# A change to a kernel

A Trainium2 kernel in raw Bass for eight cores. Each change is traced through the code before it is run; then its result is given, and at the end why.

## The inputs

From the reference program:

~~~python
kernel_name = 'mk_seq_postln_d1_jaxref_1024_683f3a'
def setup_inputs(seed: int = 0):
    np.random.seed(seed)
    _w = jnp.asarray
    def _L0_attn_setup():
        import jax, jax.numpy as jnp
        import numpy as np
        DIM = 1024
        NUM_HEADS = 16
        NUM_KV_HEADS = 2
        HEAD_DIM = DIM // NUM_HEADS
        REPEATS = NUM_HEADS // NUM_KV_HEADS
        WINDOW = 256
        HALF = WINDOW // 2
        BATCH, SEQ = (2, 2048)
        key = jax.random.key(seed)
        ks = jax.random.split(key, 9)
        sc = 1.0 / np.sqrt(DIM)
        return {'x': jax.random.normal(ks[0], (BATCH, SEQ, DIM), jnp.float32), 'Wq': jax.random.normal(ks[1], (DIM, NUM_HEADS * HEAD_DIM), jnp.float32) * sc, 'bq': jax.random.normal(ks[2], (NUM_HEADS * HEAD_DIM,), jnp.float32) * 0.01, 'Wk': jax.random.normal(ks[3], (DIM, NUM_KV_HEADS * HEAD_DIM), jnp.float32) * sc, 'bk': jax.random.normal(ks[4], (NUM_KV_HEADS * HEAD_DIM,), jnp.float32) * 0.01, 'Wv': jax.random.normal(ks[5], (DIM, NUM_KV_HEADS * HEAD_DIM), jnp.float32) * sc, 'bv': jax.random.normal(ks[6], (NUM_KV_HEADS * HEAD_DIM,), jnp.float32) * 0.01, 'Wo': jax.random.normal(ks[7], (DIM, DIM), jnp.float32) * sc, 'bo': jax.random.normal(ks[8], (DIM,), jnp.float32) * 0.01}
    _L0_attn_in = _L0_attn_setup()
    def _L0_ffn_setup():
        import jax, jax.numpy as jnp
        import numpy as np
        DIM = 1024
        def _reference_tuple_inner(x, W_r, W_k, W_v, mu_r, mu_k):
            B, T, C = x.shape
            x_prev = jnp.concatenate([jnp.zeros((B, 1, C), x.dtype), x[:, :-1, :]], axis=1)
            xr = mu_r * x + (1.0 - mu_r) * x_prev
            xk = mu_k * x + (1.0 - mu_k) * x_prev
            r = jax.nn.sigmoid(jnp.einsum('btc,dc->btd', xr, W_r))
            k = jnp.einsum('btc,dc->btd', xk, W_k)
            k_act = jnp.square(jax.nn.relu(k))
            out = r * jnp.einsum('btc,dc->btd', k_act, W_v)
            new_state = x[:, -1, :]
            return (out, new_state)
        key = jax.random.key(seed)
        ks = jax.random.split(key, 6)
        B, T, C = (8, 2048, DIM)
        x = jax.random.normal(ks[0], (B, T, C), dtype=jnp.float32)
        s = 1.0 / np.sqrt(C)
        W_r = jax.random.uniform(ks[1], (C, C), jnp.float32, -s, s)
        W_k = jax.random.uniform(ks[2], (C, C), jnp.float32, -s, s)
        W_v = jax.random.uniform(ks[3], (C, C), jnp.float32, -s, s)
        mu_r = jax.random.uniform(ks[4], (C,), jnp.float32)
        mu_k = jax.random.uniform(ks[5], (C,), jnp.float32)
        return {'x': x, 'W_r': W_r, 'W_k': W_k, 'W_v': W_v, 'mu_r': mu_r, 'mu_k': mu_k}
    _L0_ffn_in = _L0_ffn_setup()
    _d = {
        "L0_attn_x": _L0_attn_in["x"],
        "L0_attn_Wq": _L0_attn_in["Wq"],
        "L0_attn_bq": _L0_attn_in["bq"],
        "L0_attn_Wk": _L0_attn_in["Wk"],
        "L0_attn_bk": _L0_attn_in["bk"],
        "L0_attn_Wv": _L0_attn_in["Wv"],
        "L0_attn_bv": _L0_attn_in["bv"],
        "L0_attn_Wo": _L0_attn_in["Wo"],
        "L0_attn_bo": _L0_attn_in["bo"],
        "L0_ffn_W_r": _L0_ffn_in["W_r"],
        "L0_ffn_W_k": _L0_ffn_in["W_k"],
        "L0_ffn_W_v": _L0_ffn_in["W_v"],
        "L0_ffn_mu_r": _L0_ffn_in["mu_r"],
        "L0_ffn_mu_k": _L0_ffn_in["mu_k"],
    }
    _x0 = _d["L0_attn_x"]
    _d["L0_attn_x"] = jax.random.normal(jax.random.fold_in(jax.random.key(seed), 1), (4, 4096, 1024), dtype=_x0.dtype)
    del _x0
    return _d
~~~

## The kernel

This version passes the check below. Parts that the changes do not touch are left out, as marked.

~~~python
import numpy as np
import concourse.bass as bass
import concourse.mybir as mybir
from concourse.bass_utils import run_bass_kernel_spmd
from contextlib import ExitStack
F32 = mybir.dt.float32
BF16 = mybir.dt.bfloat16
AF = mybir.ActivationFunctionType
ALU = mybir.AluOpType
D = 1024
KC = 8
B_ = 4
S = 4096
T = 2048
NT = 16
NR = NT + 1
XC = 2368
XO = (0, 448, 960, 1472, 1984)
XW = (448, 512, 512, 512, 384)
VT = (4, 4, 4, 4, 3)
TP = 6
QLO = (191, 0, 0, 0, 0)
QHI = (448, 512, 512, 512, 256)
KB = 320
HSTEP = 16
NSTEP = 8 * NT + 1
HROW = 2
NH = 4
F0 = 59
MIX_SLOTS = ((49, 51, 59, 1), (81, 83, 91, 1), (113, 115, 123, 1), (144, 145, 149, 2))
BIG = 1.0e30
def pos(t, i):
    n = 8 * t + i
    return n + (n >= HSTEP)
def step(n):
    if n == HSTEP:
        return None
    return divmod(n - (n > HSTEP), 8)
def row_tile(a):
    return a if a < HROW else a - 1
def q_group(t):
    return 0 if t < 2 else 1 + (t - 2) // 4
def key_group(t):
    return (t + 3) // 4
def o_slot(a):
    if a <= HROW:
        return (20, 23, 28)[a]
    return pos(row_tile(a), 7) + 8
def zx_slot(a):
    return 13 + 2 * a if a < 2 else o_slot(a - 2) + 5
def av_slot(t, half):
    return pos(t, 4 * half + 3) + 5
TPS = sorted([(pos(t, i) + 3, t, i) for t in range(TP) for i in range(8)]
             + [(HSTEP + 3, None, 0)], key=lambda x: x[0])
TP_INDEX = {(t, i): k for k, (_, t, i) in enumerate(TPS)}
TP_AT = {}
for _n, _t, _i in TPS:
    TP_AT.setdefault(_n, []).append((_t, _i))
AV = sorted([(av_slot(t, h), t, h) for t in range(NT) for h in range(2)] + [(HSTEP + 6, None, 0)],
            key=lambda x: x[0])
AV_INDEX = {(t, h): k for k, (_, t, h) in enumerate(AV)}
AV_AT = {}
for _n, _t, _h in AV:
    AV_AT.setdefault(_n, []).append((_t, _h))
def row_last_av(a):
    return AV_INDEX[(None, 0)] if a == HROW else AV_INDEX[(row_tile(a), 1)]
def row_first_av(a):
    return AV_INDEX[(None, 0)] if a == HROW else AV_INDEX[(row_tile(a), 0)]
def plan_units():
    units, slots = [], {}
    def put(n, u):
        slots.setdefault(n, []).append(len(units))
        units.append(u)
# ... lines 74 to 103 left out
    assert not early
    return units, slots, n
UNITS, SLOT, NUNIT = plan_units()
INDEX = {u: k for k, u in enumerate(UNITS)}
UNIT_SLOT = {k: n for n, us in SLOT.items() for k in us}
NSLOT = NUNIT + 8
BY_ACT = "Kqkr"
ACT_COUNT, DVE_COUNT = [], []
for _u in UNITS:
    ACT_COUNT.append((ACT_COUNT[-1] if ACT_COUNT else 0) + (_u[0] in BY_ACT))
    DVE_COUNT.append((DVE_COUNT[-1] if DVE_COUNT else 0) + (_u[0] not in BY_ACT))
def slot_of(u):
    return UNIT_SLOT[INDEX[u]]
def mix_plan():
    at = {}
    for h, (d, xk, xr, rate) in enumerate(MIX_SLOTS):
        for c in range(2):
            at.setdefault(d + c // rate, []).append(("d", h, c))
        for c in range(8):
            at.setdefault(xk + c // rate, []).append(("xk", h, c))
            at.setdefault(xr + c // rate, []).append(("xr", h, c))
        at.setdefault(prev_slot(h), []).append(("prev", h, 0))
    return at
def prev_slot(h):
    _, _, xr, rate = MIX_SLOTS[h]
    return xr + 8 // rate
MIX = mix_plan()
def y_slot(a):
    n = o_slot(a) + 5
    t = row_tile(a)
    if a > HROW and t >= 4:
        n = max(n, prev_slot(t // 4 - 1) + 1 + t % 4)
    return n
def build_nc():
    nc = bass.Bass("TRN2", target_bir_lowering=False)
    st = ExitStack()
    def dram(name, shape, kind="ExternalInput"):
        return nc.dram_tensor(name, shape, F32, kind=kind)
    def sb(name, shape, dt=BF16):
        return st.enter_context(nc.sbuf_tensor(name, shape, dt))
    def sem(name):
        return st.enter_context(nc.semaphore(name))
# ... lines 146 to 163 left out
    w16o = sb("w16o", [128, KC, D])
    w16r = sb("w16r", [128, KC, D])
    w16kf = sb("w16kf", [128, KC, D])
    w16vf = sb("w16vf", [128, KC, D])
    qy = sb("qy", [128, NT, 8, 128])
# ... lines 169 to 175 left out
    ao = sb("ao", [128, 2, 8, 128])
# ... lines 177 to 179 left out
    zb = sb("zb", [128, 2, D], F32)
    junk = sb("junk", [128, D])
    bo16 = sb("bo16", [1, D])
    ones1 = sb("ones1", [1, 128])
# ... lines 184 to 190 left out
    rall = sb("rall", [128, 2, 16], F32)
    shal = sb("shal", [128, 2], F32)
    st1 = sb("st1", [128, 2, 12], F32)
    st2 = sb("st2", [128, 2, 12], F32)
    mhalf = sb("mhalf", [128, 1], F32)
    psc = st.enter_context(nc.psum_tensor("psc", [128, 4, 512], F32))
    po = st.enter_context(nc.psum_tensor("po", [128, 2, 256], F32))
    ptp = st.enter_context(nc.psum_tensor("ptp", [128, 1024], BF16))
    pm = st.enter_context(nc.psum_tensor("pm", [128, 2, 512], F32))
    def xt(g, kc, lo, hi):
        return bufx[:, g % 2, kc * XW[g] + lo:kc * XW[g] + hi]
    w16k = early[:, 0:1024].rearrange("p (a b) -> p a b", b=128)
    w16v = early[:, 1024:2048].rearrange("p (a b) -> p a b", b=128)
    q0 = early[:, 2048:2048 + 8 * 257].rearrange("p (a b) -> p a b", b=257)
    dif = early[:, 0:4096].rearrange("p (a b) -> p a b", b=512)
    xk = bufx[:, 1, :].rearrange("p (a b) -> p a b", b=512)
    xr = bufx[:, 0, :].rearrange("p (a b) -> p a b", b=512)
    kact = bufq[:, 0:4, :].rearrange("p a (b c) -> p (a b) c", c=512)
    th = [bufq[:, 4 + 2 * h:6 + 2 * h, :].bitcast(F32).rearrange("p a b -> p (a b)") for h in range(2)]
    bq_s, bk_s = cols[:, 0:8], cols[:, 8:9]
    m_lo, m_hi = cols[:, 10:11], cols[:, 11:12]
    mur_s, muk_s = cols[:, 12:20], cols[:, 20:28]
    d_cols, d_mask, d_ident, d_bo = sem("d_cols"), sem("d_mask"), sem("d_ident"), sem("d_bo")
    d_wk, d_wv, d_wo = sem("d_wk"), sem("d_wv"), sem("d_wo")
    d_wr, d_wkf, d_wvf = sem("d_wr"), sem("d_wkf"), sem("d_wvf")
    d_wq = [sem("d_wq%d" % j) for j in range(8)]
# ... lines 217 to 219 left out
    d_out = [sem("d_out%d" % j) for j in range(2)]
    d_pt = [sem("d_pt%d" % j) for j in range(4)]
    d_bv = sem("d_bv")
    d_yT = [sem("d_yT%d" % j) for j in range(4)]
    d_yh = sem("d_yh")
    s_qk, s_mm, s_av, s_tp, s_c = sem("s_qk"), sem("s_mm"), sem("s_av"), sem("s_tp"), sem("s_c")
    s_cst, s_mx, s_rc, s_nm = sem("s_cst"), sem("s_mx"), sem("s_rc"), sem("s_nm")
    s_rch, s_nmh, s_qh = sem("s_rch"), sem("s_nmh"), sem("s_qh")
    s_te = sem("s_te")
    s_ed, s_z2, s_pc, s_d, s_mix = sem("s_ed"), sem("s_z2"), sem("s_pc"), sem("s_d"), sem("s_mix")
    s_ex, s_ea, s_ao, s_sq1 = sem("s_ex"), sem("s_ea"), sem("s_ao"), sem("s_sq1")
    s_y, s_ka, s_sq2, s_o = sem("s_y"), sem("s_ka"), sem("s_sq2"), sem("s_o")
    s_p, s_ln1, s_ln2 = sem("s_p"), sem("s_ln1"), sem("s_ln2")
    def tensor(e):
        def masked(n, x, g, s, kind):
            edges = psc[64 * s:64 * s + 64, 2 * (n % 2) + x, 0:KB] \
                .rearrange("p (c w) -> p c w", w=64)[:, 0:5:4, :]
            return e.matmul(edges, ident[64 * g:64 * g + 64, 64 * g:64 * g + 64], mask[64 * g:64 * g + 64, kind, :, :],
                            start=False, stop=True, tile_position=(64 * g, 64 * s), skip_group_check=True)
        def scores(n):
            if n >= 2:
                e.wait_ge(s_ex, n - 1)
            if n == HSTEP:
                e.wait_ge(s_qh, 1)
# ... lines 244 to 247 left out
                for g in range(2):
                    mm = masked(n, 0, g, g, 1)
                mm.then_inc(s_qk, 1)
                return
            t, i = step(n)
            if i == 0:
                e.wait_ge(s_ea, ACT_COUNT[INDEX[("K", key_group(t), 0)]])
            if t in (0, 2, 6, 10, 14):
                e.wait_ge(s_ea, ACT_COUNT[INDEX[("q", q_group(t), i)]])
            for x in range(2):
                for g in range(2):
# ... lines 259 to 266 left out
                                  start=True, stop=False, tile_position=(64 * g, 64 * s),
                                  skip_group_check=True)
            for x in range(2):
                for g in range(2):
                    mm = masked(n, x, g, g ^ x, 0)
            mm.then_inc(s_qk, 1)
        def unit(u):
            kind, a, b = UNITS[u]
            bank = u % 2
            if u >= 2:
                if UNITS[u - 2][0] in BY_ACT:
                    e.wait_ge(s_ea, ACT_COUNT[u - 2])
                else:
                    e.wait_ge(s_ed, DVE_COUNT[u - 2])
            if kind == "K":
                if a >= 1:
                    e.wait_ge(d_xt[a], 64)
                else:
                    e.wait_ge(d_wk, 16)
                for kc in range(KC):
                    if a == 0 and kc % 2 == 0:
                        e.wait_ge(d_x0[kc // 2], 16)
                    mm = e.matmul(pm[:, bank, 0:XW[a]], w16k[:, kc, :], xt(a, kc, 0, XW[a]),
                                  start=(kc == 0), stop=(kc == KC - 1))
            elif kind == "V":
                if a == 0:
                    e.wait_ge(d_wv, 16)
                    for kc in range(KC):
                        e.matmul(pm[64:128, bank, 0:128], xt(0, kc, 0, 64), w16v[:, kc, :],
                                 start=(kc == 0), stop=(kc == KC - 1), tile_position=(0, 64))
                for j in range(a == 0, VT[a]):
                    lo = 128 * j - 64 * (a == 0)
                    for kc in range(KC):
                        mm = e.matmul(pm[:, bank, 128 * j:128 * j + 128], xt(a, kc, lo, lo + 128),
                                      w16v[:, kc, :], start=(kc == 0), stop=(kc == KC - 1))
            elif kind == "q":
                if a == 0:
                    e.wait_ge(d_wq[b], 16)
                for kc in range(KC):
                    mm = e.matmul(pm[:, bank, 0:QHI[a] - QLO[a]],
                                  bufq[:, b, 128 * kc:128 * kc + 128],
                                  xt(a, kc, QLO[a], QHI[a]),
                                  start=(kc == 0), stop=(kc == KC - 1))
            elif kind == "o":
                if b == 0:
                    e.wait_ge(s_ao, row_last_av(a) + 1)
                if a == 0 and b == 0:
                    e.wait_ge(d_wo, 128)
                    e.wait_ge(d_bo, 16)
                    e.wait_ge(s_cst, 1)
                for kc in range(KC):
                    e.matmul(pm[:, bank, :], ao[:, a % 2, kc, :], w16o[:, kc, 512 * b:512 * b + 512],
                             start=(kc == 0), stop=False)
                mm = e.matmul(pm[:, bank, :], ones1[:, :], bo16[:, 512 * b:512 * b + 512],
                              start=False, stop=True)
            elif kind == "k":
                if a == 0 and b == 0:
                    e.wait_ge(d_wkf, 128)
                for kc in range(KC):
                    if b == 0:
                        e.wait_ge(s_mix, 16 * a + kc + 1)
                    mm = e.matmul(pm[:, bank, :], w16kf[:, kc, 128 * b:128 * b + 128], xk[:, kc, :],
                                  start=(kc == 0), stop=(kc == KC - 1))
            elif kind == "r":
                h, t = divmod(a, 4)
                if a == 0 and b == 0:
                    e.wait_ge(d_wr, 128)
                if t == 0 and b == 0:
                    e.wait_ge(s_mix, 16 * h + 16)
                for kc in range(KC):
                    mm = e.matmul(pm[:, bank, :], xr[:, kc, 128 * t:128 * t + 128],
                                  w16r[:, kc, 512 * b:512 * b + 512],
                                  start=(kc == 0), stop=(kc == KC - 1))
            else:
                h, t = divmod(a, 4)
                if t == 0 and b == 0:
                    e.wait_ge(s_ka, 8 * h + 8)
                if a == 0 and b == 0:
                    e.wait_ge(d_wvf, 128)
                for kc in range(KC):
                    mm = e.matmul(pm[:, bank, :], kact[:, kc, 128 * t:128 * t + 128],
                                  w16vf[:, kc, 512 * b:512 * b + 512],
                                  start=(kc == 0), stop=(kc == KC - 1))
            mm.then_inc(s_mm, 1)
        def p_chunks(t, i):
            k = TP_INDEX[(t, i)]
            if k >= 1:
                e.wait_ge(s_te, k)
            if t is None:
                e.wait_ge(s_nmh, 1)
            else:
                e.wait_ge(s_nm, 4 * t + i // 2 + 1)
            p = ph if t is None else p16[:, i, :]
            for c in range(3 if t is None else 5):
                mm = e.transpose(ptp[:, 128 * c:128 * c + 128], p[:, 128 * c:128 * c + 128], ident[:, :])
            mm.then_inc(s_tp, 1)
        def values(t, half):
            if AV_INDEX[(t, half)] >= 1:
                e.wait_ge(s_ao, AV_INDEX[(t, half)])
            if t < TP:
                e.wait_ge(s_te, TP_INDEX[(t, 4 * half + 3)] + 1)
            else:
                e.wait_ge(d_pt[2 * half], 16 * (t - TP + 1))
                e.wait_ge(d_pt[2 * half + 1], 16 * (t - TP + 1))
            if half == 0:
                e.wait_ge(s_ed, DVE_COUNT[INDEX[("V", min((t + 3) // 4, 4), 0)]])
            pairs = slice(4 * half, 4 * half + 4)
            for x in range(2):
                for k in range(2):
                    for g in range(2):
                        s = g ^ x
                        e.matmul(po[64 * g:64 * g + 64, x, :],
                                 v16[:, t + 1 + x + k, 64 * g:64 * g + 64],
                                 pt[:, pairs, 3 * x + k, 64 * s:64 * s + 64],
                                 start=(k == 0), stop=False,
                                 tile_position=(0, 64 * g), skip_group_check=True)
                if x == 1:
                    e.wait_ge(s_c, AV_INDEX[(t, half)] + (AV_INDEX[(t, half)] < AV_INDEX[(None, 0)]))
                for g in range(2):
                    s = g ^ x
                    mm = e.matmul(po[64 * g:64 * g + 64, x, :],
                                  v16[64 * x:64 * x + 64, t + 3 - 2 * x, 64 * g:64 * g + 64],
                                  pt[64 * x:64 * x + 64, pairs, 2, 64 * s:64 * s + 64],
                                  start=False, stop=True,
                                  tile_position=(64 * x, 64 * g), skip_group_check=True)
                if x == 0:
                    mm.then_inc(s_c, 1)
            mm.then_inc(s_av, 1)
        def values_halo():
            e.wait_ge(s_ao, AV_INDEX[(None, 0)])
            e.wait_ge(s_te, TP_INDEX[(None, 0)] + 1)
            for k in range(2):
                for g in range(2):
                    e.matmul(po[64 * g:64 * g + 64, 0, 0:8], v16[:, 1 + k, 64 * g:64 * g + 64],
                             pth[:, 1 + k, 64 * g:64 * g + 64:8],
                             start=(k == 0), stop=False,
                             tile_position=(0, 64 * g), skip_group_check=True)
            for g in range(2):
                mm = e.matmul(po[64 * g:64 * g + 64, 0, 0:8], v16[64:128, 0, 64 * g:64 * g + 64],
                              pth[64:128, 0, 64 * g:64 * g + 64:8],
                              start=False, stop=True,
                              tile_position=(64, 64 * g), skip_group_check=True)
            mm.then_inc(s_av, 1)
        for u in SLOT[-1]:
            unit(u)
        e.wait_ge(d_mask, 16)
        e.wait_ge(d_ident, 16)
        scores(0)
        for n in range(NSLOT):
            if n + 1 < NSTEP:
# ... lines 417 to 426 left out
    def scalar(e):
        e.add_instruction(mybir.InstLoadActFuncSet(
            name=nc.get_next_instruction_name(), act_func_set_id=0, ins=[], outs=[]))
        def exps(n):
            if n == HSTEP:
                e.wait_ge(s_mx, n + 1)
                e.activation(ph[:, 64:384], psc[:, 2 * (n % 2), 0:KB], AF.Exp,
                             bias=nmax[:, n % 4, 0:1],
                             accum_out=shal[:, 0:1]).then_inc(s_ex, 1)
                return
            t, i = step(n)
            if 1 <= t <= TP and i % 2 == 0:
                e.wait_ge(s_tp, TP_INDEX[(t - 1, i + 1)] + 1)
            elif t > TP and i % 2 == 0:
                e.wait_ge(d_pt[i // 2], 16 * (t - TP))
            e.wait_ge(s_mx, n + 1)
            for x in range(2):
                a = e.activation(p16[:, i, KB * x:KB * x + KB], psc[:, 2 * (n % 2) + x, 0:KB], AF.Exp,
                                 bias=nmax[:, n % 4, x:x + 1],
                                 accum_out=sall[:, t % 2, 2 * i + x:2 * i + x + 1])
            a.then_inc(s_ex, 1)
        def evac(u):
            kind, a, b = UNITS[u]
            if kind not in BY_ACT:
                return
            src = pm[:, u % 2, :]
            e.wait_ge(s_mm, u + 1)
            if kind == "K":
                if a == 0:
                    e.wait_ge(s_cst, 1)
                dst = k16[:, XO[a]:XO[a] + XW[a]]
                if a == 0:
                    e.activation(dst[:, 0:192], src[:, 0:192], AF.Identity, bias=bkm[:, 0:1])
                    e.activation(dst[:, 192:448], src[:, 192:448], AF.Identity,
                                 bias=bk_s).then_inc(s_ea, 1)
                elif a == 4:
                    e.activation(dst[:, 0:256], src[:, 0:256], AF.Identity, bias=bk_s)
                    e.activation(dst[:, 256:384], src[:, 256:384], AF.Identity,
                                 bias=bkm[:, 1:2]).then_inc(s_ea, 1)
                else:
                    e.activation(dst, src, AF.Identity, bias=bk_s).then_inc(s_ea, 1)
            elif kind == "q":
                if a == 0:
                    if b == 0:
                        e.wait_ge(d_cols, 16)
                    e.activation(q0[:, b, :], src[:, 0:257], AF.Identity,
                                 bias=bq_s[:, b:b + 1]).then_inc(s_ea, 1)
                else:
                    w = QHI[a]
                    t0 = 2 + 4 * (a - 1)
                    e.activation(qy[:, t0:t0 + w // 128, b, :],
                                 src[:, 0:w].rearrange("p (t c) -> p t c", c=128),
                                 AF.Identity, bias=bq_s[:, b:b + 1]).then_inc(s_ea, 1)
            elif kind == "k":
                e.activation(krelu[:, b % 2, :], src, AF.Relu).then_inc(s_ea, 1)
            else:
                if a == 0 and b == 0:
                    e.wait_ge(s_mm, INDEX[("q", 4, 7)] + 1)
                if a >= 2 and b == 0:
                    e.wait_ge(s_ed, DVE_COUNT[INDEX[("v", a - 2, 1)]])
                e.activation(th[a % 2][:, 512 * b:512 * b + 512], src, AF.Tanh,
                             scale=0.5).then_inc(s_ea, 1)
        def square(h, dc):
            e.wait_ge(s_ea, ACT_COUNT[INDEX[("k", h, dc)]])
            if h >= 1 and dc == 0:
                e.wait_ge(s_mm, INDEX[("v", 4 * h - 1, 1)] + 1)
            if h == 0 and dc == 0:
                e.wait_ge(s_mm, INDEX[("q", 4, 7)] + 1)
            e.activation(kact[:, dc, :], krelu[:, dc % 2, :], AF.Square).then_inc(s_ka, 1)
        def ao_out(t, half):
            k = AV_INDEX[(t, half)]
# ... lines 498 to 501 left out
            if t is None:
                e.activation(ao[:, a % 2, :, :],
                             po[:, 0, 0:8].unsqueeze(2).broadcast_to([128, 8, 128]),
                             AF.Copy).then_inc(s_ao, 1)
                return
            e.activation(ao[:, a % 2, 4 * half:4 * half + 4, :].rearrange("p i (x q) -> p x i q", q=64),
                         po[:, :, :].rearrange("p x (i q) -> p x i q", q=64),
                         AF.Copy).then_inc(s_ao, 1)
        def y_place(a):
            return junk[:, :] if a == HROW else qy[:, row_tile(a), :, :].rearrange("p a b -> p (a b)")
        for u in SLOT[-1]:
            evac(u)
        for n in range(NSLOT):
# ... lines 515 to 521 left out
            for a in range(NR):
                if n == o_slot(a) + 2:
                    e.wait_ge(s_ed, DVE_COUNT[INDEX[("o", a, 1)]])
                    e.activation(y_place(a), zx[:, a % 2, :], AF.Square,
                                 scale=1.0 / 32.0, accum_out=st1[:, a % 2, 2:3]).then_inc(s_sq1, 1)
                if n == o_slot(a) + 4:
                    e.wait_ge(s_ln1, a + 1)
                    e.activation(y_place(a), zx[:, a % 2, :], AF.Identity, scale=st1[:, a % 2, 8:9],
                                 bias=st1[:, a % 2, 9:10]).then_inc(s_y, 1)
            for r in range(NT):
                if n == slot_of(("v", r, 1)) + 1:
                    e.wait_ge(s_z2, r + 1)
                    e.activation(junk[:, :], zb[:, r % 2, :], AF.Square,
                                 scale=1.0 / 32.0, accum_out=st2[:, r % 2, 2:3]).then_inc(s_sq2, 1)
                if n == slot_of(("v", r, 1)) + 3:
                    e.wait_ge(s_ln2, r + 1)
                    e.activation(zb[:, r % 2, :], zb[:, r % 2, :], AF.Identity,
                                 scale=st2[:, r % 2, 8:9],
                                 bias=st2[:, r % 2, 9:10]).then_inc(s_o, 1)
            for u in SLOT.get(n, ()):
                evac(u)
    def vector(e):
        e.memset(mhalf[:, :], -0.5)
        e.memset(ones1[:, :], 1.0)
        e.memset(ph[:, 0:64], 0.0)
        e.wait_ge(d_cols, 16)
        e.tensor_tensor(bkm[:, 0:1], bk_s, m_lo, ALU.mult)
        e.tensor_tensor(bkm[:, 1:2], bk_s, m_hi, ALU.mult).then_inc(s_cst, 1)
        def maxima(n):
            e.wait_ge(s_qk, n + 1)
            b = 1 if n == HSTEP else 2
            e.tensor_reduce(nmax[:, n % 4, 0:b], psc[:, 2 * (n % 2):2 * (n % 2) + b, 0:KB],
                            mybir.AxisListType.X, ALU.max, negate=True).then_inc(s_mx, 1)
        def recip(t, j):
            e.wait_ge(s_ex, pos(t, 2 * j + 1) + 1)
            e.reciprocal(rall[:, t % 2, 4 * j:4 * j + 4], sall[:, t % 2, 4 * j:4 * j + 4]).then_inc(s_rc, 1)
        def norm(t, j, i):
            if i % 2 == 0:
                e.wait_ge(s_rc, 4 * t + j + 1)
            for x in range(2):
                p = p16[:, i, KB * x:KB * x + KB]
                op = e.tensor_scalar(p, p, rall[:, t % 2, 2 * i + x:2 * i + x + 1], None, ALU.mult)
            if i % 2 == 1:
                op.then_inc(s_nm, 1)
        def norm_halo():
            e.wait_ge(s_ex, HSTEP + 1)
            e.reciprocal(shal[:, 1:2], shal[:, 0:1]).then_inc(s_rch, 1)
            e.wait_ge(s_rch, 1)
            e.tensor_scalar(ph[:, 64:384], ph[:, 64:384], shal[:, 1:2], None, ALU.mult).then_inc(s_nmh, 1)
        def evac(u):
            kind, a, b = UNITS[u]
            if kind in BY_ACT:
                return
            src = pm[:, u % 2, :]
            e.wait_ge(s_mm, u + 1)
            if kind == "V":
                def rows(p0, j0, j1, m):
                    w = 128 * (j1 - j0)
                    return e.scalar_tensor_tensor(
                        v16[p0:128, 4 * a + j0:4 * a + j1, :],
                        bv_b[p0:128, :].unsqueeze(1).broadcast_to([128 - p0, j1 - j0, 128]), m,
                        src[p0:128, 128 * j0:128 * j0 + w].rearrange("p (j d) -> p j d", d=128),
                        ALU.mult, ALU.add)
                if a == 0:
                    e.wait_ge(d_bv, 16)
                    rows(64, 0, 1, m_lo[64:128, :])
                    rows(0, 1, 2, m_lo)
                    rows(0, 2, 4, 1.0).then_inc(s_ed, 1)
                elif a == 4:
                    rows(0, 0, 2, 1.0)
                    rows(0, 2, 3, m_hi).then_inc(s_ed, 1)
                else:
                    rows(0, 0, 4, 1.0).then_inc(s_ed, 1)
            elif kind == "o":
                z = zx[:, a % 2, 512 * b:512 * b + 512]
                if b == 0:
                    e.wait_ge(d_xres[a % 2], 16 * (a // 2 + 1))
                e.scalar_tensor_tensor(z, src, 1.0, z, ALU.mult, ALU.add,
                                       accum_out=st1[:, a % 2, b:b + 1]).then_inc(s_ed, 1)
            else:
                e.wait_ge(s_ea, ACT_COUNT[INDEX[("r", a, b)]])
                if a >= 2 and b == 0:
                    e.wait_ge(d_out[a % 2], 16 * (a // 2))
                e.scalar_tensor_tensor(zb[:, a % 2, 512 * b:512 * b + 512],
                                       th[a % 2][:, 512 * b:512 * b + 512], 1.0, src,
                                       ALU.add, ALU.mult).then_inc(s_ed, 1)
                if b == 1:
                    e.wait_ge(s_ed, DVE_COUNT[u])
                    e.scalar_tensor_tensor(zb[:, a % 2, :], zb[:, a % 2, :], 0.5,
                                           qy[:, a, :, :].rearrange("p a b -> p (a b)"),
                                           ALU.mult, ALU.add,
                                           accum_out=st2[:, a % 2, 0:1]).then_inc(s_z2, 1)
        def mix(op, h, c):
            if op == "d":
# ... lines 616 to 627 left out
            else:
                if op == "xk" and c in (0, 4):
                    e.wait_ge(s_d, 2 * h + 1 + c // 4)
                if c == 0:
                    last = [("q", 3, 7), ("k", h - 1, 7)] if op == "xk" else [("q", 4, 7), ("r", 4 * h - 1, 1)]
                    e.wait_ge(s_mm, INDEX[last[h >= 1]] + 1)
                dst, mu = (xk, muk_s) if op == "xk" else (xr, mur_s)
                e.scalar_tensor_tensor(dst[:, c, :], dif[:, c, :], mu[:, c:c + 1],
                                       yT[:, c, 15:527], ALU.mult, ALU.add).then_inc(s_mix, 1)
        def p_out(t, i):
            k = TP_INDEX[(t, i)]
            e.wait_ge(s_tp, k + 1)
            if t is not None and t >= 1:
                e.wait_ge(s_av, AV_INDEX[(t - 1, i // 4)] + 1)
            dst = pth if t is None else pt[:, i, :, :]
            last = 3 if t is None else 5
            e.tensor_copy(dst[:, :, :], ptp[:, 0:128 * last].rearrange("p (c q) -> p c q", q=128)).then_inc(s_te, 1)
        maxima(0)
        for n in range(NSLOT):
            if n + 1 < NSTEP:
                maxima(n + 1)
            for t, i in TP_AT.get(n - 1, ()):
                p_out(t, i)
            for t in range(NT):
                for j in range(4):
                    if n == pos(t, 2 * j + 1) + 1:
# ... lines 654 to 657 left out
            if n == HSTEP - 4:
                e.wait_ge(s_ea, ACT_COUNT[INDEX[("q", 0, 7)]])
                e.tensor_copy(qh[:, :].rearrange("p (i r) -> p i r", r=8),
                              q0[:, :, 0:1].broadcast_to([128, 8, 8])).then_inc(s_qh, 1)
# ... lines 662 to 667 left out
    def gpsimd(e):
        def x_piece(g, j):
            w = 2 * XW[g]
            e.dma_start(bufx[:, g % 2, w * j:w * j + w], xt_in[g].ap()[j]) \
                .then_inc(d_x0[j] if g == 0 else d_xt[g], 16)
        def wq_piece(j):
            e.dma_start(bufq[:, j, :], wq_in.ap()[j]).then_inc(d_wq[j], 16)
# ... lines 675 to 689 left out
        def small(ins):
            nonlocal n_p
            n_p += 1
            ins.then_inc(s_p, 1)
            e.wait_ge(s_p, n_p)
        def mean(stat, two):
            more = stat[:, 1:2] if two else 0.0
            small(e.tensor_scalar(stat[:, 4:5], stat[:, 0:1], more, -1.0 / D, ALU.add, ALU.mult))
            small(e.tensor_scalar(stat[:, 5:6], stat[:, 4:5], stat[:, 4:5], -1e-5, ALU.mult, ALU.add))
        def rstd(stat, masked, done):
            small(e.tensor_tensor(stat[:, 7:8], stat[:, 2:3], stat[:, 5:6], ALU.subtract))
            if masked:
                small(e.tensor_tensor(stat[:, 10:11], stat[:, 7:8], mhalf[:, :], ALU.pow))
                small(e.tensor_tensor(stat[:, 8:9], stat[:, 10:11], m_lo, ALU.mult))
            else:
                small(e.tensor_tensor(stat[:, 8:9], stat[:, 7:8], mhalf[:, :], ALU.pow))
            e.tensor_tensor(stat[:, 9:10], stat[:, 4:5], stat[:, 8:9], ALU.mult).then_inc(done, 1)
        e.wait_ge(s_cst, 1)
        for n in range(NSLOT):
# ... lines 709 to 718 left out
            if 23 <= n < 31:
                e.dma_start(w16kf[:, n - 23, :], wkf_in.ap()[n - 23]).then_inc(d_wkf, 16)
            if 34 <= n < 38:
                if n == 34:
                    e.wait_ge(s_mm, INDEX[("q", 2, 7)] + 1)
                x_piece(4, n - 34)
            if 38 <= n < 46:
                e.dma_start(w16r[:, n - 38, :], wr_in.ap()[n - 38]).then_inc(d_wr, 16)
            if 47 <= n < 55:
                e.dma_start(w16vf[:, n - 47, :], wvf_in.ap()[n - 47]).then_inc(d_wvf, 16)
            for a in range(NR):
                if n == o_slot(a) + 2:
                    e.wait_ge(s_ed, DVE_COUNT[INDEX[("o", a, 1)]])
                    mean(st1[:, a % 2, :], True)
                    e.wait_ge(s_sq1, a + 1)
                    rstd(st1[:, a % 2, :], a == HROW, s_ln1)
            for r in range(NT):
                if n == slot_of(("v", r, 1)) + 1:
                    e.wait_ge(s_z2, r + 1)
                    mean(st2[:, r % 2, :], False)
                    e.wait_ge(s_sq2, r + 1)
                    rstd(st2[:, r % 2, :], False, s_ln2)
    def sync(e):
        e.dma_start(cols[:, :], cols_in.ap()).then_inc(d_cols, 16)
        e.dma_start(bv_b[:, :], bv_in.ap()).then_inc(d_bv, 16)
        def p_transpose(t, j):
            e.wait_ge(s_nm, 4 * t + j + 1)
            if t >= 1:
                e.wait_ge(s_av, AV_INDEX[(t - 1, j // 2)] + 1)
            e.dma_start(pt[:, 2 * j:2 * j + 2, :, :].rearrange("p a c q -> p (a c) q"),
                        p16[:, 2 * j:2 * j + 2, :].rearrange("p a b -> p (a b)"),
                        transpose=True).then_inc(d_pt[j], 16)
        def y_transpose(a):
            e.wait_ge(s_y, a + 1)
            if a == HROW:
                e.dma_start(yT[:, :, 0:16], junk[0:16, :], transpose=True).then_inc(d_yh, 16)
                return
            h, t = divmod(row_tile(a), 4)
            if h >= 1 and t == 0:
                e.wait_ge(s_pc, h)
            e.dma_start(yT[:, :, 16 + 128 * t:144 + 128 * t],
                        qy[:, row_tile(a), :, :].rearrange("p a b -> p (a b)"),
                        transpose=True).then_inc(d_yT[t], 16)
        def residual(a):
            if a >= 2:
                e.wait_ge(s_y, a - 1)
            e.dma_start(zx[:, a % 2, :], xres.ap()[128 * a:128 * a + 128, :]).then_inc(d_xres[a % 2], 16)
        for n in range(NSLOT):
            for a in range(NR):
                if n == zx_slot(a):
                    residual(a)
            for t in range(TP, NT):
                for j in range(4):
                    if n == pos(t, 2 * j + 1) + 2:
                        p_transpose(t, j)
            for a in range(NR):
                if n == y_slot(a):
                    y_transpose(a)
            for r in range(NT):
                if n == slot_of(("v", r, 1)) + 4:
                    e.wait_ge(s_o, r + 1)
                    e.dma_start(out.ap()[128 * r:128 * r + 128, :], zb[:, r % 2, :]) \
                        .then_inc(d_out[r % 2], 16)
        e.wait_ge(d_out[0], 16 * NT // 2)
        e.wait_ge(d_out[1], 16 * NT // 2)
    with nc.Block() as block:
        @block.sync
        def _(e):
            sync(e)
        @block.gpsimd
        def _(e):
            gpsimd(e)
        @block.tensor
        def _(e):
            tensor(e)
        @block.scalar
        def _(e):
            scalar(e)
        @block.vector
        def _(e):
            vector(e)
# ... lines 800 to 802 left out
_NC_CACHE = None
def _get_nc():
    global _NC_CACHE
    if _NC_CACHE is None:
        _NC_CACHE = build_nc()
    return _NC_CACHE
def _by_chunks(w):
    return np.ascontiguousarray(w.reshape(KC, 128, w.shape[1]))
def _rows_first(w):
    n = w.shape[1]
    return np.ascontiguousarray(w.reshape(KC, 128, n).transpose(1, 0, 2))
# ... lines 814 to 825 left out
    shared = dict(
        wq=np.ascontiguousarray(wq.reshape(128, KC, 8, 128).transpose(2, 0, 1, 3)).reshape(8, 128, D),
        wk=_rows_first(np.asarray(L0_attn_Wk, np.float32)).reshape(128, D),
        wv=_rows_first(np.asarray(L0_attn_Wv, np.float32)).reshape(128, D),
        wo=_by_chunks(np.asarray(L0_attn_Wo, np.float32)[order, :]),
        wr=_by_chunks(np.asarray(L0_ffn_W_r, np.float32).T),
# ... lines 832 to 840 left out
    for core in range(8):
        b, h = divmod(core, 2)
        t0 = h * T
        lo = t0 - 192
# ... lines 845 to 865 left out
def kernel(**inputs):
    in_maps = _host_inputs(**inputs)
    nc = _get_nc()
    res = run_bass_kernel_spmd(nc, in_maps, core_ids=list(range(8)))
    full = np.empty((B_, S, D), dtype=np.float32)
    for core in range(8):
        b, h = divmod(core, 2)
        full[b, h * T:(h + 1) * T, :] = np.asarray(res.results[core]["out"])
    return full
~~~

## The check

Each version is built for the chip and then run in the instruction-level simulator with its race detector on. The run must end, and the outputs must be finite and agree with the reference within bounds. A version can fail by a data race, a semaphore race, a deadlock, NaN or inf, wrong values, a read of memory that it has not written, or a refusal by the build. The simulator fills memory that was never written with NaN and refuses most reads of bytes that still belong to an earlier tile.

## Change 1, to the kernel above

~~~diff
--- before.py
+++ after.py
@@ -19,6 +19,7 @@
 XW = (448, 512, 512, 512, 384)
 VT = (4, 4, 4, 4, 3)
 TP = 6
+WARM = (44, 3, 6, 5)
 QLO = (191, 0, 0, 0, 0)
 QHI = (448, 512, 512, 512, 256)
 KB = 320
@@ -107,6 +108,7 @@
 INDEX = {u: k for k, u in enumerate(UNITS)}
 UNIT_SLOT = {k: n for n, us in SLOT.items() for k in us}
 NSLOT = NUNIT + 8
+TAIL = min(u for n, us in SLOT.items() if n > NSTEP for u in us)
 BY_ACT = "Kqkr"
 ACT_COUNT, DVE_COUNT = [], []
 for _u in UNITS:
@@ -194,8 +196,8 @@
     st2 = sb("st2", [128, 2, 12], F32)
     mhalf = sb("mhalf", [128, 1], F32)
     psc = st.enter_context(nc.psum_tensor("psc", [128, 4, 512], F32))
-    po = st.enter_context(nc.psum_tensor("po", [128, 2, 256], F32))
-    ptp = st.enter_context(nc.psum_tensor("ptp", [128, 1024], BF16))
+    po = st.enter_context(nc.psum_tensor("po", [128, 2, 512], F32))
+    ptp = po[:, 1, :].bitcast(BF16)
     pm = st.enter_context(nc.psum_tensor("pm", [128, 2, 512], F32))
     def xt(g, kc, lo, hi):
         return bufx[:, g % 2, kc * XW[g] + lo:kc * XW[g] + hi]
@@ -207,6 +209,12 @@
     xr = bufx[:, 0, :].rearrange("p (a b) -> p a b", b=512)
     kact = bufq[:, 0:4, :].rearrange("p a (b c) -> p (a b) c", c=512)
     th = [bufq[:, 4 + 2 * h:6 + 2 * h, :].bitcast(F32).rearrange("p a b -> p (a b)") for h in range(2)]
+    po_warm = po[:, 0, :]
+    def po_x(t, x):
+        return po[:, 0, 256 * x:256 * x + 256] if t < TP else po[:, x, 0:256]
+    def place(u):
+        k = (u - TAIL) % 4 if u >= TAIL else u % 2
+        return pm[:, (k + TAIL) % 2, :] if k < 2 else psc[:, k - 2, :]
     bq_s, bk_s = cols[:, 0:8], cols[:, 8:9]
     m_lo, m_hi = cols[:, 10:11], cols[:, 11:12]
     mur_s, muk_s = cols[:, 12:20], cols[:, 20:28]
@@ -225,10 +233,11 @@
     s_qk, s_mm, s_av, s_tp, s_c = sem("s_qk"), sem("s_mm"), sem("s_av"), sem("s_tp"), sem("s_c")
     s_cst, s_mx, s_rc, s_nm = sem("s_cst"), sem("s_mx"), sem("s_rc"), sem("s_nm")
     s_rch, s_nmh, s_qh = sem("s_rch"), sem("s_nmh"), sem("s_qh")
-    s_te = sem("s_te")
+    s_te, s_wz = sem("s_te"), sem("s_wz")
     s_ed, s_z2, s_pc, s_d, s_mix = sem("s_ed"), sem("s_z2"), sem("s_pc"), sem("s_d"), sem("s_mix")
     s_ex, s_ea, s_ao, s_sq1 = sem("s_ex"), sem("s_ea"), sem("s_ao"), sem("s_sq1")
     s_y, s_ka, s_sq2, s_o = sem("s_y"), sem("s_ka"), sem("s_sq2"), sem("s_o")
+    s_oh = sem("s_oh")
     s_p, s_ln1, s_ln2 = sem("s_p"), sem("s_ln1"), sem("s_ln2")
     def tensor(e):
         def masked(n, x, g, s, kind):
@@ -270,14 +279,19 @@
                 for g in range(2):
                     mm = masked(n, x, g, g ^ x, 0)
             mm.then_inc(s_qk, 1)
+        def warm(n):
+            for _ in range(n):
+                e.matmul(po_warm, junk[:, 0:128], junk[:, 128:640], start=True, stop=True)
         def unit(u):
             kind, a, b = UNITS[u]
-            bank = u % 2
-            if u >= 2:
-                if UNITS[u - 2][0] in BY_ACT:
-                    e.wait_ge(s_ea, ACT_COUNT[u - 2])
+            last = u - (4 if u >= TAIL + 4 else 2)
+            if TAIL + 2 <= u < TAIL + 4:
+                e.wait_ge(s_ex, NSTEP)
+            elif u >= 2:
+                if UNITS[last][0] in BY_ACT:
+                    e.wait_ge(s_ea, ACT_COUNT[last])
                 else:
-                    e.wait_ge(s_ed, DVE_COUNT[u - 2])
+                    e.wait_ge(s_ed, DVE_COUNT[last])
             if kind == "K":
                 if a >= 1:
                     e.wait_ge(d_xt[a], 64)
@@ -285,25 +299,29 @@
                     e.wait_ge(d_wk, 16)
                 for kc in range(KC):
                     if a == 0 and kc % 2 == 0:
+                        if kc:
+                            warm(WARM[1])
                         e.wait_ge(d_x0[kc // 2], 16)
-                    mm = e.matmul(pm[:, bank, 0:XW[a]], w16k[:, kc, :], xt(a, kc, 0, XW[a]),
+                    mm = e.matmul(place(u)[:, 0:XW[a]], w16k[:, kc, :], xt(a, kc, 0, XW[a]),
                                   start=(kc == 0), stop=(kc == KC - 1))
             elif kind == "V":
                 if a == 0:
                     e.wait_ge(d_wv, 16)
                     for kc in range(KC):
-                        e.matmul(pm[64:128, bank, 0:128], xt(0, kc, 0, 64), w16v[:, kc, :],
+                        e.matmul(place(u)[64:128, 0:128], xt(0, kc, 0, 64), w16v[:, kc, :],
                                  start=(kc == 0), stop=(kc == KC - 1), tile_position=(0, 64))
                 for j in range(a == 0, VT[a]):
                     lo = 128 * j - 64 * (a == 0)
                     for kc in range(KC):
-                        mm = e.matmul(pm[:, bank, 128 * j:128 * j + 128], xt(a, kc, lo, lo + 128),
+                        mm = e.matmul(place(u)[:, 128 * j:128 * j + 128], xt(a, kc, lo, lo + 128),
                                       w16v[:, kc, :], start=(kc == 0), stop=(kc == KC - 1))
             elif kind == "q":
                 if a == 0:
+                    if b < 2:
+                        warm(WARM[2 + b])
                     e.wait_ge(d_wq[b], 16)
                 for kc in range(KC):
-                    mm = e.matmul(pm[:, bank, 0:QHI[a] - QLO[a]],
+                    mm = e.matmul(place(u)[:, 0:QHI[a] - QLO[a]],
                                   bufq[:, b, 128 * kc:128 * kc + 128],
                                   xt(a, kc, QLO[a], QHI[a]),
                                   start=(kc == 0), stop=(kc == KC - 1))
@@ -315,9 +333,9 @@
                     e.wait_ge(d_bo, 16)
                     e.wait_ge(s_cst, 1)
                 for kc in range(KC):
-                    e.matmul(pm[:, bank, :], ao[:, a % 2, kc, :], w16o[:, kc, 512 * b:512 * b + 512],
+                    e.matmul(place(u), ao[:, a % 2, kc, :], w16o[:, kc, 512 * b:512 * b + 512],
                              start=(kc == 0), stop=False)
-                mm = e.matmul(pm[:, bank, :], ones1[:, :], bo16[:, 512 * b:512 * b + 512],
+                mm = e.matmul(place(u), ones1[:, :], bo16[:, 512 * b:512 * b + 512],
                               start=False, stop=True)
             elif kind == "k":
                 if a == 0 and b == 0:
@@ -325,7 +343,7 @@
                 for kc in range(KC):
                     if b == 0:
                         e.wait_ge(s_mix, 16 * a + kc + 1)
-                    mm = e.matmul(pm[:, bank, :], w16kf[:, kc, 128 * b:128 * b + 128], xk[:, kc, :],
+                    mm = e.matmul(place(u), w16kf[:, kc, 128 * b:128 * b + 128], xk[:, kc, :],
                                   start=(kc == 0), stop=(kc == KC - 1))
             elif kind == "r":
                 h, t = divmod(a, 4)
@@ -334,7 +352,7 @@
                 if t == 0 and b == 0:
                     e.wait_ge(s_mix, 16 * h + 16)
                 for kc in range(KC):
-                    mm = e.matmul(pm[:, bank, :], xr[:, kc, 128 * t:128 * t + 128],
+                    mm = e.matmul(place(u), xr[:, kc, 128 * t:128 * t + 128],
                                   w16r[:, kc, 512 * b:512 * b + 512],
                                   start=(kc == 0), stop=(kc == KC - 1))
             else:
@@ -344,7 +362,7 @@
                 if a == 0 and b == 0:
                     e.wait_ge(d_wvf, 128)
                 for kc in range(KC):
-                    mm = e.matmul(pm[:, bank, :], kact[:, kc, 128 * t:128 * t + 128],
+                    mm = e.matmul(place(u), kact[:, kc, 128 * t:128 * t + 128],
                                   w16vf[:, kc, 512 * b:512 * b + 512],
                                   start=(kc == 0), stop=(kc == KC - 1))
             mm.then_inc(s_mm, 1)
@@ -371,26 +389,35 @@
             if half == 0:
                 e.wait_ge(s_ed, DVE_COUNT[INDEX[("V", min((t + 3) // 4, 4), 0)]])
             pairs = slice(4 * half, 4 * half + 4)
-            for x in range(2):
+            if t == TP and half == 0:
+                e.wait_ge(s_te, len(TPS))
+            def whole(x):
                 for k in range(2):
                     for g in range(2):
                         s = g ^ x
-                        e.matmul(po[64 * g:64 * g + 64, x, :],
+                        e.matmul(po_x(t, x)[64 * g:64 * g + 64, :],
                                  v16[:, t + 1 + x + k, 64 * g:64 * g + 64],
                                  pt[:, pairs, 3 * x + k, 64 * s:64 * s + 64],
                                  start=(k == 0), stop=False,
                                  tile_position=(0, 64 * g), skip_group_check=True)
-                if x == 1:
-                    e.wait_ge(s_c, AV_INDEX[(t, half)] + (AV_INDEX[(t, half)] < AV_INDEX[(None, 0)]))
+            def shared(x):
                 for g in range(2):
                     s = g ^ x
-                    mm = e.matmul(po[64 * g:64 * g + 64, x, :],
+                    mm = e.matmul(po_x(t, x)[64 * g:64 * g + 64, :],
                                   v16[64 * x:64 * x + 64, t + 3 - 2 * x, 64 * g:64 * g + 64],
                                   pt[64 * x:64 * x + 64, pairs, 2, 64 * s:64 * s + 64],
                                   start=False, stop=True,
                                   tile_position=(64 * x, 64 * g), skip_group_check=True)
-                if x == 0:
-                    mm.then_inc(s_c, 1)
+                return mm
+            whole(0)
+            if t < TP:
+                shared(0).then_inc(s_c, 1)
+                whole(1)
+                e.wait_ge(s_c, AV_INDEX[(t, half)] + (AV_INDEX[(t, half)] < AV_INDEX[(None, 0)]))
+            else:
+                whole(1)
+                shared(0)
+            mm = shared(1)
             mm.then_inc(s_av, 1)
         def values_halo():
             e.wait_ge(s_ao, AV_INDEX[(None, 0)])
@@ -407,6 +434,8 @@
                               start=False, stop=True,
                               tile_position=(64, 64 * g), skip_group_check=True)
             mm.then_inc(s_av, 1)
+        e.wait_ge(s_wz, 1)
+        warm(WARM[0])
         for u in SLOT[-1]:
             unit(u)
         e.wait_ge(d_mask, 16)
@@ -449,7 +478,7 @@
             kind, a, b = UNITS[u]
             if kind not in BY_ACT:
                 return
-            src = pm[:, u % 2, :]
+            src = place(u)
             e.wait_ge(s_mm, u + 1)
             if kind == "K":
                 if a == 0:
@@ -505,7 +534,8 @@
                              AF.Copy).then_inc(s_ao, 1)
                 return
             e.activation(ao[:, a % 2, 4 * half:4 * half + 4, :].rearrange("p i (x q) -> p x i q", q=64),
-                         po[:, :, :].rearrange("p x (i q) -> p x i q", q=64),
+                         (po[:, 0, :].rearrange("p (x i q) -> p x i q", x=2, q=64) if t < TP
+                          else po[:, :, 0:256].rearrange("p x (i q) -> p x i q", q=64)),
                          AF.Copy).then_inc(s_ao, 1)
         def y_place(a):
             return junk[:, :] if a == HROW else qy[:, row_tile(a), :, :].rearrange("p a b -> p (a b)")
@@ -529,18 +559,27 @@
                     e.activation(y_place(a), zx[:, a % 2, :], AF.Identity, scale=st1[:, a % 2, 8:9],
                                  bias=st1[:, a % 2, 9:10]).then_inc(s_y, 1)
             for r in range(NT):
-                if n == slot_of(("v", r, 1)) + 1:
+                if r == NT - 1:
+                    for b in range(2):
+                        if n == slot_of(("v", r, b)) + 1:
+                            e.wait_ge(s_z2, r + 1 + b)
+                            e.activation(junk[:, 512 * b:512 * b + 512], zb[:, r % 2, 512 * b:512 * b + 512],
+                                         AF.Square, scale=1.0 / 32.0,
+                                         accum_out=st2[:, r % 2, 10 + b:11 + b]).then_inc(s_sq2, 1)
+                elif n == slot_of(("v", r, 1)) + 1:
                     e.wait_ge(s_z2, r + 1)
                     e.activation(junk[:, :], zb[:, r % 2, :], AF.Square,
                                  scale=1.0 / 32.0, accum_out=st2[:, r % 2, 2:3]).then_inc(s_sq2, 1)
                 if n == slot_of(("v", r, 1)) + 3:
                     e.wait_ge(s_ln2, r + 1)
-                    e.activation(zb[:, r % 2, :], zb[:, r % 2, :], AF.Identity,
+                    w = 512 if r == NT - 1 else D
+                    e.activation(zb[:, r % 2, 0:w], zb[:, r % 2, 0:w], AF.Identity,
                                  scale=st2[:, r % 2, 8:9],
                                  bias=st2[:, r % 2, 9:10]).then_inc(s_o, 1)
             for u in SLOT.get(n, ()):
                 evac(u)
     def vector(e):
+        e.memset(junk[:, 0:640], 0.0).then_inc(s_wz, 1)
         e.memset(mhalf[:, :], -0.5)
         e.memset(ones1[:, :], 1.0)
         e.memset(ph[:, 0:64], 0.0)
@@ -572,7 +611,7 @@
             kind, a, b = UNITS[u]
             if kind in BY_ACT:
                 return
-            src = pm[:, u % 2, :]
+            src = place(u)
             e.wait_ge(s_mm, u + 1)
             if kind == "V":
                 def rows(p0, j0, j1, m):
@@ -605,7 +644,14 @@
                 e.scalar_tensor_tensor(zb[:, a % 2, 512 * b:512 * b + 512],
                                        th[a % 2][:, 512 * b:512 * b + 512], 1.0, src,
                                        ALU.add, ALU.mult).then_inc(s_ed, 1)
-                if b == 1:
+                if a == NT - 1:
+                    e.wait_ge(s_ed, DVE_COUNT[u])
+                    e.scalar_tensor_tensor(zb[:, a % 2, 512 * b:512 * b + 512],
+                                           zb[:, a % 2, 512 * b:512 * b + 512], 0.5,
+                                           qy[:, a, 4 * b:4 * b + 4, :].rearrange("p a b -> p (a b)"),
+                                           ALU.mult, ALU.add,
+                                           accum_out=st2[:, a % 2, b:b + 1]).then_inc(s_z2, 1)
+                elif b == 1:
                     e.wait_ge(s_ed, DVE_COUNT[u])
                     e.scalar_tensor_tensor(zb[:, a % 2, :], zb[:, a % 2, :], 0.5,
                                            qy[:, a, :, :].rearrange("p a b -> p (a b)"),
@@ -644,6 +690,11 @@
             e.tensor_copy(dst[:, :, :], ptp[:, 0:128 * last].rearrange("p (c q) -> p c q", q=128)).then_inc(s_te, 1)
         maxima(0)
         for n in range(NSLOT):
+            if n == slot_of(("v", NT - 1, 1)) + 3:
+                r = NT - 1
+                e.wait_ge(s_ln2, NT)
+                e.tensor_scalar(zb[:, r % 2, 512:1024], zb[:, r % 2, 512:1024], st2[:, r % 2, 8:9],
+                                st2[:, r % 2, 9:10], ALU.mult, ALU.add).then_inc(s_oh, 1)
             if n + 1 < NSTEP:
                 maxima(n + 1)
             for t, i in TP_AT.get(n - 1, ()):
@@ -734,9 +785,12 @@
                     rstd(st1[:, a % 2, :], a == HROW, s_ln1)
             for r in range(NT):
                 if n == slot_of(("v", r, 1)) + 1:
-                    e.wait_ge(s_z2, r + 1)
-                    mean(st2[:, r % 2, :], False)
-                    e.wait_ge(s_sq2, r + 1)
+                    e.wait_ge(s_z2, r + 1 + (r == NT - 1))
+                    mean(st2[:, r % 2, :], r == NT - 1)
+                    e.wait_ge(s_sq2, r + 1 + (r == NT - 1))
+                    if r == NT - 1:
+                        small(e.tensor_tensor(st2[:, r % 2, 2:3], st2[:, r % 2, 10:11],
+                                              st2[:, r % 2, 11:12], ALU.add))
                     rstd(st2[:, r % 2, :], False, s_ln2)
     def sync(e):
         e.dma_start(cols[:, :], cols_in.ap()).then_inc(d_cols, 16)
@@ -777,10 +831,17 @@
             for r in range(NT):
                 if n == slot_of(("v", r, 1)) + 4:
                     e.wait_ge(s_o, r + 1)
+                    if r == NT - 1:
+                        for b in range(2):
+                            if b == 1:
+                                e.wait_ge(s_oh, 1)
+                            e.dma_start(out.ap()[128 * r:128 * r + 128, 512 * b:512 * b + 512],
+                                        zb[:, r % 2, 512 * b:512 * b + 512]).then_inc(d_out[r % 2], 16)
+                        continue
                     e.dma_start(out.ap()[128 * r:128 * r + 128, :], zb[:, r % 2, :]) \
                         .then_inc(d_out[r % 2], 16)
         e.wait_ge(d_out[0], 16 * NT // 2)
-        e.wait_ge(d_out[1], 16 * NT // 2)
+        e.wait_ge(d_out[1], 16 * NT // 2 + 16)
     with nc.Block() as block:
         @block.sync
         def _(e):
~~~

### Trace

1. The diff, in order.
   - `WARM` and `TAIL` (first unit index at slots above NSTEP = 129).
   - `po` grows to two banks; `ptp` becomes a BF16 view of `po` bank 1.
   - `po_warm`, `po_x` and `place` are added. `place` maps units to `pm`, and late ones to `psc` banks 0 and 1.
   - Semaphores `s_wz` and `s_oh` are added.
   - Tensor: `warm` matmuls read `junk`; unit waits look back 4 in the tail; `values` is split into `whole` and `shared`.
   - Scalar: `ao_out` source, half-row squares for row 15, half-width apply.
   - Vector: `junk` memset, row 15 by halves, half apply incrementing `s_oh`.
   - Gpsimd: two-part mean and square sum for row 15.
   - Sync: two output DMAs for row 15; final `d_out[1]` wait of 144.

2. PSUM space. Before: `psc` 4, `po` 1, `ptp` 1, `pm` 2 banks. After: 4 + 2 + 2 = 8. The view `po[:, 1, :].bitcast(BF16)` is 512 fp32 = 1024 bf16, the old `ptp` width. It fits exactly.

3. Does anything read `junk` before it is written? `e.memset(junk[:, 0:640], 0.0).then_inc(s_wz, 1)` opens the vector queue, and the tensor queue starts with `e.wait_ge(s_wz, 1)`. `warm` reads columns 0:128 and 128:640, all covered. The first later writer is the halo row on ScalarE, `y_place(2)` at slot 28 + 2 = 30, behind `s_ed` of `("o", 2, 1)`. That increment follows tensor work issued after every `warm`. Closed.

4. Can `warm` clobber live sums? It writes `po` bank 0. Its calls lie at the start, inside K group 0 and in q(0,0) and q(0,1), which scores 0 and 1 need. The first `values` is at slot pos(0,3) + 5 = 8. The open K group is in `pm`, and the Trainium skill's PSUM page limits the flag clearing of a starting matmul to its own bank and quadrants. The sums survive.

5. Does `ptp` in `po` bank 1 meet `values`? For t < 6 both x halves lie in bank 0 at 0:256 and 256:512. Transposes end at slot pos(5,7) + 3 = 51; t = 6 half 0 comes at pos(6,3) + 5 = 57 and first waits `e.wait_ge(s_te, len(TPS))`, 49. There are 6·8 + 1 = 49 increments, each on the `p_out` copy. Bank 1 is free by then.

6. Row tiles. For t < TP, `shared(0)` uses rows 0 and `shared(1)` rows 64 in one bank; the `s_c` wait remains between them. Its value counts the halo correctly: index + 1 before the halo entry, index after it. In bank 0, x = 0 is complete before `whole(1)` clears flags. For t ≥ TP the two `shared` calls use different banks, so no wait is needed. `ao_out` reads `po[:, 0, :]` as (x i q) = 2·4·64 or `po[:, :, 0:256]`, matching `po_x`. Some lines of `ao_out` are left out, but the next `values` still waits on `s_ao`.

7. Row 15. `s_z2` has 15 increments from rows 0 to 14, then 16 and 17; ScalarE waits 16 + b and gpsimd 17. `s_sq2` likewise reaches 17. The squares go to columns 10 and 11 of a 12-column `st2`, gpsimd adds them into column 2, and `mean(..., True)` adds columns 0 and 1. Both column writers are ordered after row 13 by `d_out[1]` ≥ 112. The ScalarE and VectorE applies touch disjoint halves after `s_ln2` 16. DMA half 1 waits on `s_oh`. Odd rows give 7 + 2 = 9 DMAs, 144. All agree.

8. Tail use of `psc`: units TAIL + 2 and TAIL + 3 wait `s_ex` ≥ 129, which is all exps, each behind its maxima. From TAIL + 4 on, `last = u - 4` is the same bank's previous user. That part holds.

9. Does the switch of bank map at TAIL keep the two-back wait valid? Code: `k = (u - TAIL) % 4 if u >= TAIL else u % 2`, then `pm[:, (k + TAIL) % 2, :]` for k < 2. Below TAIL the bank is (u + TAIL) % 2.
   - TAIL even, say 136: 134 → 0, 135 → 1, 136 → 0, 137 → 1. Good.
   - TAIL odd, say 135: 133 → (1 + 135) % 2 = 0, 134 → (0 + 135) % 2 = 1, 135 → (0 + 135) % 2 = 1. Units 134 and 135 share bank 1, and `last` for 135 is 133.

   So the parity decides.

10. Parity. `plan_units` is mostly left out, so the count comes from other constants. K, V and q give 5 + 5 + 40 = 50 units. `o_slot` is 20, 23, 28, 32, 40, 48, 56 for rows 0 to 6, adding 14 o units: 64 before `F0 = 59`, if the FFN starts there. `MIX_SLOTS` repeats every 32 slots, and one FFN group holds 8 k + 8 r + 8 v = 24 units. Four o rows per group add 8, making 32, one per slot. Slots 59 to 90 and 91 to 122 therefore hold 32 each. Slots 123 to 129 hold 7, including o(15) at 128 and 129. That gives TAIL = 64 + 64 + 7 = 135, odd. The remaining 45 units agree: 3 + 8 + 8 of group 2, 2 o, 24 of group 3. This count is an inference from spacing.

11. The consequence for TAIL = 135: unit 134 would be o(15,1), unit 135 k(2,5). Unit 135 waits only `s_ed` for unit 133; b is not 0, so it has no `s_mix` wait. VectorE's read `src = place(134)` in `pm` bank 1 comes after its evacuation of 133. Nothing makes TensorE's starting matmul on bank 1 await that read. The Trainium skill's PSUM page makes a TensorE write beside a VectorE read in one bank and quadrant a collision. Unit 136 falls in bank 0 and waits on 134, later than its user 133, so only one pair is exposed.

12. Weighing. Warm-up, the `po`/`ptp` overlay, row-15 halves and semaphore totals close on printed lines. The one open place is the bank map at TAIL, whose inferred odd parity leaves a TensorE write unordered with a VectorE read. The forecast is a data race in `pm`, with the doubt that the parity rests on lines left out.

Verdict before the run: it fails with a data race (chance of passing: 38 in 100).

### Result

The version failed with a data race.

~~~text
PsumBankConflict: PSUM bank conflict (core 0): DVE READ(pm) and the earlier PE WRITE(pm) both use PSUM bank 7, partitions 0-31, and nothing orders them: the earlier instruction is PE instruction #2945 and engine DVE is only synchronized with PE instructions through #2925.
Prior Instruction I-4254 :  PE Matmult out=[dt.float32@pm_set+512:[[1024, 128], [1, 512]]] in=[dt.bfloat16@bufx_set+7680:[[8192, 128], [1, 512]], dt.bfloat16@w16kf_set+7808:[[8192, 128], [1, 128]]] start_tensor_calc=False stop_tensor_calc=True tile_size=(128, 128) tile_position=(0, 0)  update:S[s_mm]++1
Current Instruction I-6754 : DVE TensorScalarPtr out=[dt.float32@zx_set+1536:[[2048, 128], [1, 512]], dt.float32@st1_set+13:[[24, 128], [1, 1]]] in=[dt.float32@pm_set+512:[[1024, 128], [1, 512]], 1, dt.float32@zx_set+1536:[[2048, 128], [1, 512]]] op0=AluOpType.mult reverse0=False op1=AluOpType.add reverse1=False apply_transpose=False is_tensor_scalar_addr=False is_scalar_tensor_tensor=True is_tensor_tensor_scan=False negate_second_output=False  update:S[s_ed]++1
~~~

## Trying a fix

Steps 9 to 11 found this. PE #2945, reading w16kf_set+7808 (kc 7, b 5), fills pm_set+512 for a k unit while DVE still reads that bank for an odd row's second o half (zx_set+1536). Below TAIL, place must yield bank u % 2.

~~~diff
--- before.py
+++ after.py
@@ -214,5 +214,5 @@
         return po[:, 0, 256 * x:256 * x + 256] if t < TP else po[:, x, 0:256]
     def place(u):
-        k = (u - TAIL) % 4 if u >= TAIL else u % 2
+        k = (u - TAIL) % (4 if u >= TAIL else 2)
         return pm[:, (k + TAIL) % 2, :] if k < 2 else psc[:, k - 2, :]
     bq_s, bk_s = cols[:, 0:8], cols[:, 8:9]
~~~

Below TAIL the bank becomes (u - TAIL + TAIL) % 2 = u % 2. TAIL then reuses the bank of TAIL - 2, and TAIL + 1 that of TAIL - 1, exactly as their waits assume, for either parity. Writers and readers share place, and no count or space changes. The risk is a fault hidden later in the tail, in the four-bank rotation or row 15's halves; their printed waits close, so a pass is likely. Chance of passing: 90 in 100.

The patched version passed the check.

The pass confirms that the bank map was the fault, and no other shows; the patched version was not run on a chip. It cures the fault, adds no wait, and gives up nothing of the change. "Below TAIL, `place` must yield bank u % 2" is too strong: leaving those units at `(u + TAIL) % 2` and giving unit TAIL + k bank k for k < 2 would also line up with the waits. "While DVE still reads that bank" says more than the message does: it reports that nothing orders the two accesses, and it lists the write as the earlier one, so the read could also find the `k` sums in place of its own.

## Why change 1 failed

The deciding rule is the code's two-back wait, `last = u - (4 if u >= TAIL + 4 else 2)`, which orders a unit's write only after the evacuation of the unit two before. Before the change, `bank = u % 2` protected these lines.

A chip could be harmed: per the Trainium skill's PSUM page, such a collision, when the two accesses overlap in time, raises an error and the reader mostly gets wrong data. An early starting matmul could also overwrite unread sums.

The trace in hindsight. The forecast was right, by the right cause. Steps 9 to 11 decided it: bank map, parity, pair. Step 10 rests on the left-out `plan_units`; its guess is borne out, since the message pairs a `k` unit of b = 5 with half 1 of an odd `o` row, as step 11 named them, and its remaining 45 fit 180 − 135. The message prints neither the row nor the FFN group.

False in step 10: "`MIX_SLOTS` repeats every 32 slots". The starts are 49, 81, 113, 144, so the last gap is 31 and the last entry's rate is 2. The count to TAIL uses only the first three, so 135 is unaffected.

The result settles the parity doubt of step 12. The patched version keeps the warm-up, `po`/`ptp` overlay and row-15 code, so its pass agrees with those closings.

To carry over. When a bank map gains a second regime at some index, work out the banks of the last two units of the old regime and of the first user of each bank in the new one, for both parities where the index is computed. Then check that the wait for bank reuse covers the evacuation of that bank's previous user; a wait on that evacuation or on a later one by the same engine does.
